# A change to a kernel

A Trainium2 kernel in raw Bass. Each change is traced through the code before it is run; then its result is given, and at the end why.

## The inputs

From the reference program:

~~~python
kernel_name = 'mk_dlrm_tower_d1_rec_r8_325c94'
~~~

The reference program's inputs, by name, type and shape:

~~~text
dense_ctx: float32 [2048, 16]
ids: int32 [2048, 40]
tbl_0: float32 [12500, 64]
tbl_1: float32 [1250, 64]
tbl_2: float32 [1250, 64]
tbl_3: float32 [125000, 64]
tbl_4: float32 [1250, 64]
tbl_5: float32 [12500, 64]
tbl_6: float32 [125000, 64]
tbl_7: float32 [1000, 64]
tbl_8: float32 [1000, 64]
tbl_9: float32 [125000, 64]
tbl_10: float32 [12500, 64]
tbl_11: float32 [1250, 64]
tbl_12: float32 [12500, 64]
tbl_13: float32 [1250, 64]
tbl_14: float32 [1000, 64]
tbl_15: float32 [1250, 64]
tbl_16: float32 [1250, 64]
tbl_17: float32 [1250, 64]
tbl_18: float32 [1250, 64]
tbl_19: float32 [1250, 64]
tbl_20: float32 [1000, 64]
tbl_21: float32 [1000, 64]
tbl_22: float32 [1250, 64]
tbl_23: float32 [1000, 64]
tbl_24: float32 [1250, 64]
tbl_25: float32 [12500, 64]
tbl_26: float32 [12500, 64]
tbl_27: float32 [1250, 64]
tbl_28: float32 [1250, 64]
tbl_29: float32 [12500, 64]
tbl_30: float32 [1250, 64]
tbl_31: float32 [1000, 64]
tbl_32: float32 [1000, 64]
tbl_33: float32 [1000, 64]
tbl_34: float32 [1000, 64]
tbl_35: float32 [1250, 64]
tbl_36: float32 [1250, 64]
tbl_37: float32 [1000, 64]
tbl_38: float32 [1000, 64]
tbl_39: float32 [1250, 64]
W_top1: float32 [796, 512]
b_top1: float32 [512]
W_top2: float32 [512, 256]
b_top2: float32 [256]
W_top3: float32 [256, 1]
L0_rec_W: float32 [780, 64, 64]
~~~

## The kernel

This version passes the check below.

~~~python
import concourse.bass as bass
import concourse.mybir as mybir
import numpy as np
from contextlib import ExitStack
B, F, D, DENSE = 2048, 40, 64, 16
N1, N2 = 512, 256
P128 = 128
GROUPS = 4
GB = B // GROUPS
TILES = GB // P128
PAIRS = F // 2
def unit_list():
    out = []
    for k in reversed(range(PAIRS)):
        out += [(k, jp) for jp in range(PAIRS - 1, k, -1)]
        if k % 2 == 0:
            out.append((k, k))
    return out
UNITS = unit_list()
NU = len(UNITS)
QUADS = NU // 2
ZT = 7
FIRST_QUADS = QUADS - 32 * (ZT // 2)
DENSE_ROW = 16
W_COLS = 2 * D
W_UNITS, W_SLOTS = 10, 3
W_LOADS = NU // W_UNITS
START = {}
for _n, (_k, _jp) in enumerate(UNITS):
    START.setdefault(_k, _n)
START[PAIRS - 1] = 0
def z_part(q):
    return (0, q) if q < FIRST_QUADS else (1 + (q - FIRST_QUADS) // 32, (q - FIRST_QUADS) % 32)
def part_end(p):
    return FIRST_QUADS + 32 * p
def z_place(block, half):
    part, at = z_part(block // 4)
    if part == 0:
        return 32 * (block % 4) + 2 * at + half, 0
    return 32 * (block % 4) + at, 2 * part - 1 + half
def unit_pairs(n):
    k, jp = UNITS[n]
    if k == jp:
        return [(0, 1, 2 * k, 2 * k + 1, False), (1, 0, 2 * k + 2, 2 * k + 3, True)]
    return [(b, h, 2 * k + b, 2 * jp + h, False) for b in range(2) for h in range(2)]
def z_slot(g, t):
    return ZT if t == 0 and g % 2 else t
U_SLOTS, P_SLOTS, STAGE_SLOTS = 3, 12, 6
BATCH = 2
PACE = 6.4
RAMP_UNITS, UNITS_PER_PAIR, PAIR_LEAD = 112, 10, 18
MLP_STEPS = N1 // P128 + N2 // P128 + 1
TOTAL = GROUPS * NU
def tr_at(m):
    g, r = divmod(m, PAIRS)
    if g == 0:
        first = START[PAIRS - 1 - r]
        return first - 0.5 + 0.01 * r if r < 9 else min(first - 4.5, PACE * m - 16)
    return RAMP_UNITS + UNITS_PER_PAIR * (m - PAIRS) + PAIR_LEAD + 0.3
def gather_after(m, i):
    if m < PAIRS:
        return 0
    return RAMP_UNITS + UNITS_PER_PAIR * (m - PAIRS) + i * UNITS_PER_PAIR // (2 * TILES)
def red_at(q):
    batch = 2 * q // BATCH
    return min((batch + 3) * BATCH - 0.5 + 0.0001 * (q % BATCH), TOTAL - 0.4 + 0.0001 * q)
def mlp_at(g, m):
    at = red_at((g + 1) * QUADS - 1)
    if g == GROUPS - 1:
        return at + 0.01 * (m + 1)
    return at + (m + 1) * BATCH + 0.1 + (BATCH if m >= 4 else 0) + (BATCH if m == 6 else 0)
def pe_order():
    steps = [(tr_at(m), ("tr", *divmod(m, PAIRS))) for m in range(GROUPS * PAIRS)]
    steps += [(n, ("main", *divmod(n, NU))) for n in range(TOTAL)]
    steps += [(red_at(q), ("red", *divmod(q, QUADS))) for q in range(GROUPS * QUADS)]
    steps += [(mlp_at(g, m), ("mlp", g, m)) for g in range(GROUPS) for m in range(MLP_STEPS)]
    return [s for _, s in sorted(steps, key=lambda x: x[0])]
PE_STEPS = pe_order()
U_USES = [s for s in PE_STEPS if s[0] != "red"]
U_AT = {s: k for k, s in enumerate(U_USES)}
ZP = 1 + ZT // 2
def act_order():
    steps = [(tr_at(m) + 0.001, ("v", *divmod(m, PAIRS))) for m in range(GROUPS * PAIRS)]
    steps += [(red_at(g * QUADS + part_end(p) - 1) + 0.001, ("z", g, p)) for g in range(GROUPS) for p in range(ZP)]
    steps += [(mlp_at(g, m) + 0.001, ("mlp", g, m)) for g in range(GROUPS) for m in range(MLP_STEPS)]
    return [s for _, s in sorted(steps, key=lambda x: x[0])]
def build(nc, ids, tables, dense_t, w_units, w1, b1, w2, b2, w3, y):
    fp32, i32 = mybir.dt.float32, mybir.dt.int32
    ALU = mybir.AluOpType
    ACT = mybir.ActivationFunctionType
    ctx = ExitStack()
    with ctx:
        def sb(name, shape, dt=fp32):
            return ctx.enter_context(nc.sbuf_tensor(name, shape, dt))
        def sem(name):
            return ctx.enter_context(nc.semaphore(name))
        V = sb("V", [P128, 2, PAIRS, GB])
        wf = sb("wf", [P128, W_SLOTS, W_UNITS * W_COLS])
        P = sb("P", [P128, P_SLOTS, 2, GB])
        z = sb("z", [P128, ZT + 1, GB])
        w1s = sb("w1s", [P128, ZT, N1])
        w2s = sb("w2s", [P128, N1 // P128, N2])
        w3s = sb("w3s", [P128, N2 // P128])
        b1s = sb("b1s", [P128, N1 // P128])
        b2s = sb("b2s", [P128, N2 // P128])
        h1 = sb("h1", [P128, N1 // P128, GB])
        h2 = sb("h2", [P128, N2 // P128, GB])
        ys = sb("ys", [P128, GB])
        stage = sb("stage", [P128, STAGE_SLOTS, TILES, P128])
        idx = sb("idx", [P128, GROUPS * TILES, F], i32)
        ident = sb("ident", [P128, P128])
        sel = sb("sel", [P128, 62])
        half = sb("half", [P128, 63])
        Ups = ctx.enter_context(nc.psum_tensor("Ups", [P128, U_SLOTS, 2, GB], fp32))
        Zps = ctx.enter_context(nc.psum_tensor("Zps", [P128, 2, GB], fp32))
        idx_loaded = sem("idx_loaded")
        consts_loaded = sem("consts_loaded")
        ident_zeroed = sem("ident_zeroed")
        ident_ready = sem("ident_ready")
        sel_zeroed = sem("sel_zeroed")
        sel_ready = sem("sel_ready")
        gathered = [sem(f"gathered{n}") for n in range(STAGE_SLOTS)]
        wf_loaded = [sem(f"wf_loaded{n}") for n in range(W_SLOTS)]
        dense_loaded = sem("dense_loaded")
        tr_done = sem("tr_done")
        main_done = sem("main_done")
        red_done = sem("red_done")
        mlp_done = sem("mlp_done")
        mul_done = sem("mul_done")
        v_done = sem("v_done")
        z_done = sem("z_done")
        mlp_out = sem("mlp_out")
        y_written = sem("y_written")
        block = ctx.enter_context(nc.Block())
        def wait(eng, s, value):
            if value > 0:
                eng.wait_ge(s, value)
        @block.sync
        def _(sp):
            sp.dma_start(idx[:, :, :], ids).then_inc(idx_loaded, 16)
            for c in range(GROUPS * W_LOADS):
                if c == W_SLOTS:
                    for dst, src in (
                        (w1s[:, :, :], w1),
                        (w2s[:, :, :], w2.rearrange("(k p) n -> p k n", p=P128)),
                        (w3s[:, :], w3),
                        (b1s[:, :], b1),
                        (b2s[:, :], b2),
                    ):
                        sp.dma_start(dst, src).then_inc(consts_loaded, 16)
                wait(sp, main_done, (c - W_SLOTS + 1) * W_UNITS)
                x = c % W_LOADS
                sp.dma_start(wf[:, c % W_SLOTS, :], w_units[:, x * W_UNITS * W_COLS:(x + 1) * W_UNITS * W_COLS]
                             ).then_inc(wf_loaded[c % W_SLOTS], 16)
            sp.wait_ge(y_written, 16 * GROUPS)
        @block.gpsimd
        def _(pool):
            pool.memset(ident[:, :], 0.0).then_inc(ident_zeroed, 1)
            pool.wait_ge(ident_zeroed, 1)
            pool.affine_select(out=ident[:, :], in_=ident[:, :], compare_op=ALU.not_equal, fill=1.0, base=0,
                               pattern=[[-1, P128]], channel_multiplier=1).then_inc(ident_ready, 1)
            pool.wait_ge(idx_loaded, 16)
            for m in range(GROUPS * PAIRS):
                g, r = divmod(m, PAIRS)
                wait(pool, tr_done, m - STAGE_SLOTS + 1)
                for t in range(TILES):
                    for f in range(2):
                        wait(pool, mul_done, gather_after(m, 2 * t + f))
                        field = 2 * (PAIRS - 1 - r) + f
                        pool.indirect_dma_start(
                            out=stage[:, m % STAGE_SLOTS, t, D * f:D * f + D], out_offset=None, in_=tables[field][:, :],
                            in_offset=bass.IndirectOffsetOnAxis(ap=idx[:, g * TILES + t, field:field + 1], axis=0),
                        ).then_inc(gathered[m % STAGE_SLOTS], 16)
        @block.scalar
        def _(act):
            for kind, g, x in act_order():
                if kind == "v":
                    m = g * PAIRS + x
                    slot = U_AT[("tr", g, x)] % U_SLOTS
                    act.wait_ge(tr_done, m + 1)
                    wait(act, mul_done, (g - 1) * NU)
                    act.copy(V[:, g % 2, PAIRS - 1 - x, :], Ups[:, slot, 0, :]).then_inc(v_done, 1)
                elif kind == "z":
                    act.wait_ge(red_done, g * QUADS + part_end(x))
                    if g and x:
                        act.wait_ge(mlp_done, (g - 1) * MLP_STEPS + 4)
                    if g > 1 and not x:
                        act.wait_ge(mlp_done, (g - 2) * MLP_STEPS + 4)
                    if x:
                        act.copy(z[:, 2 * x - 1:2 * x + 1, :], Zps[:, :, :]).then_inc(z_done, 1)
                    else:
                        act.copy(z[:, z_slot(g, 0), :], Zps[:, 0, :]).then_inc(z_done, 1)
                        act.wait_ge(z_done, g * ZP + 1)
                        act.dma_start(z[DENSE_ROW:DENSE_ROW + DENSE, z_slot(g, 0), :],
                                      dense_t[:, g * GB:(g + 1) * GB]).then_inc(dense_loaded, 16)
                else:
                    slot = U_AT[("mlp", g, x)] % U_SLOTS
                    if g == 0 and x == 0:
                        act.wait_ge(consts_loaded, 16 * 5)
                    act.wait_ge(mlp_done, g * MLP_STEPS + x + 1)
                    if x < 4:
                        act.activation(h1[:, x, :], Ups[:, slot, 0, :], ACT.Relu, bias=b1s[:, x:x + 1]
                                       ).then_inc(mlp_out, 1)
                    elif x < 6:
                        act.activation(h2[:, x - 4, :], Ups[:, slot, 0, :], ACT.Relu, bias=b2s[:, x - 4:x - 3]
                                       ).then_inc(mlp_out, 1)
                    else:
                        wait(act, y_written, 16 * g)
                        act.copy(ys[0:1, :], Ups[0:1, slot, 0, :]).then_inc(mlp_out, 1)
                        act.wait_ge(mlp_out, (g + 1) * MLP_STEPS)
                        act.dma_start(y[g * GB:(g + 1) * GB, :].rearrange("n o -> o n"), ys[0:1, :]
                                      ).then_inc(y_written, 16)
        @block.vector
        def _(dve):
            dve.memset(sel[:, :], 0.0).then_inc(sel_zeroed, 1)
            dve.wait_ge(sel_zeroed, 1)
            dve.memset(sel[0:D, 30:31], 1.0).then_inc(sel_ready, 1)
            dve.memset(sel[D:P128, 31:32], 1.0).then_inc(sel_ready, 1)
            dve.memset(half[:, :], 0.0).then_inc(sel_zeroed, 1)
            dve.wait_ge(sel_zeroed, 2)
            dve.memset(half[:, 31:32], 1.0).then_inc(sel_ready, 1)
            for n in range(TOTAL):
                g, x = divmod(n, NU)
                k, jp = UNITS[x]
                slot = U_AT[("main", g, x)] % U_SLOTS
                if k == jp:
                    v = V[:, g % 2, k:k + 2, :]
                else:
                    v = V[:, g % 2, jp:jp + 1, :].to_broadcast([P128, 2, GB])
                dve.wait_ge(main_done, n + 1)
                wait(dve, red_done, (n - P_SLOTS) // 2 + 1)
                dve.tensor_tensor(P[:, n % P_SLOTS, :, :], Ups[:, slot, :, :], v, ALU.mult).then_inc(mul_done, 1)
        @block.tensor
        def _(pe):
            pe.wait_ge(ident_ready, 1)
            pe.wait_ge(sel_ready, 3)
            def wait_slot(step):
                k = U_AT[step] - U_SLOTS
                if k < 0:
                    return
                kind, g, x = U_USES[k]
                if kind == "main":
                    pe.wait_ge(mul_done, g * NU + x + 1)
                elif kind == "tr":
                    pe.wait_ge(v_done, g * PAIRS + x + 1)
                else:
                    pe.wait_ge(mlp_out, g * MLP_STEPS + x + 1)
            for step in PE_STEPS:
                kind, g, x = step
                if kind != "red":
                    wait_slot(step)
                    slot = U_AT[step] % U_SLOTS
                if kind == "tr":
                    m = g * PAIRS + x
                    pe.wait_ge(gathered[m % STAGE_SLOTS], 16 * 2 * TILES * (m // STAGE_SLOTS + 1))
                    for t in range(TILES):
                        last = pe.transpose(Ups[:, slot, 0, P128 * t:P128 * (t + 1)], stage[:, m % STAGE_SLOTS, t, :],
                                            ident[:, :])
                    last.then_inc(tr_done, 1)
                elif kind == "main":
                    n = g * NU + x
                    k, jp = UNITS[x]
                    c, u = divmod(n, W_UNITS)
                    if u == 0:
                        pe.wait_ge(wf_loaded[c % W_SLOTS], 16 * (c // W_SLOTS + 1))
                    pe.wait_ge(v_done, g * PAIRS + PAIRS - k)
                    for strip in range(4):
                        for b in range(2):
                            rows, out = slice(D * b, D * b + D), slice(32 * strip, 32 * strip + 32)
                            pair = k + 1 if b and k == jp else k
                            at = u * W_COLS + 32 * strip
                            last = pe.matmul(Ups[out, slot, b, :], wf[rows, c % W_SLOTS, at:at + 32],
                                             V[rows, g % 2, pair, :], start=True, stop=True)
                    last.then_inc(main_done, 1)
                elif kind == "red":
                    part, at = z_part(x)
                    pe.wait_ge(mul_done, g * NU + 2 * x + 2)
                    if at == 0:
                        wait(pe, z_done, g * ZP + part)
                    for strip in range(4):
                        n = g * NU + 2 * x + strip // 2
                        out = slice(32 * strip, 32 * strip + 32)
                        start, stop = at == 0, x + 1 == part_end(part)
                        if part == 0:
                            last = pe.matmul(Zps[out, 0, :], sel[:, 30 - 2 * at:62 - 2 * at],
                                             P[:, n % P_SLOTS, strip % 2, :], start=start, stop=stop)
                            continue
                        for h in range(2):
                            rows = slice(D * h, D * h + D)
                            last = pe.matmul(Zps[out, h, :], half[rows, 31 - at:63 - at],
                                             P[rows, n % P_SLOTS, strip % 2, :], start=start, stop=stop)
                    last.then_inc(red_done, 1)
                elif x < 4:
                    if x == 0:
                        pe.wait_ge(consts_loaded, 16 * 5)
                        pe.wait_ge(dense_loaded, 16 * (g + 1))
                    for k in range(ZT):
                        if x == 0 and k in (0, ZT - 2):
                            pe.wait_ge(z_done, g * ZP + (ZP if k else ZP - 1))
                        last = pe.matmul(Ups[:, slot, 0, :], w1s[:, k, P128 * x:P128 * (x + 1)], z[:, z_slot(g, k), :],
                                         start=k == 0, stop=k == ZT - 1)
                    last.then_inc(mlp_done, 1)
                elif x < 6:
                    for k in range(4):
                        if x == 4:
                            pe.wait_ge(mlp_out, g * MLP_STEPS + k + 1)
                        last = pe.matmul(Ups[:, slot, 0, :], w2s[:, k, P128 * (x - 4):P128 * (x - 3)], h1[:, k, :],
                                         start=k == 0, stop=k == 3)
                    last.then_inc(mlp_done, 1)
                else:
                    for k in range(2):
                        pe.wait_ge(mlp_out, g * MLP_STEPS + 5 + k)
                        last = pe.matmul(Ups[0:1, slot, 0, :], w3s[:, k:k + 1], h2[:, k, :], start=k == 0, stop=k == 1)
                    last.then_inc(mlp_done, 1)
def kernel(**inputs):
    import concourse.bacc as bacc
    from concourse.bass_utils import run_bass_kernel_spmd
    W = np.asarray(inputs["L0_rec_W"])
    W1 = np.asarray(inputs["W_top1"])
    first = {}
    for i in range(F):
        first[i] = sum(F - 1 - a for a in range(i))
    wu = np.zeros((2, D, NU, 2, D), W.dtype)
    w1 = np.zeros((P128, ZT, N1), W1.dtype)
    for n in range(NU):
        for block, half, i, j, turned in unit_pairs(n):
            pair = first[i] + j - i - 1
            wu[block, :, n, half, :] = W[pair].T if turned else W[pair]
            row, tile = z_place(2 * n + block, half)
            w1[row, tile] = W1[pair]
    pairs = F * (F - 1) // 2
    w1[DENSE_ROW:DENSE_ROW + DENSE, 0] = W1[pairs:]
    arrays = {
        "ids": np.ascontiguousarray(np.asarray(inputs["ids"]).reshape(B // P128, P128, F).transpose(1, 0, 2)),
        "dense_t": np.ascontiguousarray(np.asarray(inputs["dense_ctx"]).T),
        "w_units": wu.reshape(P128, NU * W_COLS),
        "w1": w1,
        "b1": np.ascontiguousarray(np.asarray(inputs["b_top1"]).reshape(-1, P128).T),
        "w2": np.ascontiguousarray(inputs["W_top2"]),
        "b2": np.ascontiguousarray(np.asarray(inputs["b_top2"]).reshape(-1, P128).T),
        "w3": np.ascontiguousarray(np.asarray(inputs["W_top3"]).reshape(-1, P128).T),
    }
    for f in range(F):
        arrays[f"tbl_{f}"] = np.ascontiguousarray(inputs[f"tbl_{f}"])
    nc = bacc.Bacc("TRN2", target_bir_lowering=False, num_devices=1)
    t = {k: nc.dram_tensor(k, a.shape, mybir.dt.from_np(a.dtype), kind="ExternalInput").ap()
         for k, a in arrays.items()}
    y = nc.dram_tensor("y", [B, 1], mybir.dt.float32, kind="ExternalOutput").ap()
    build(nc, t["ids"], [t[f"tbl_{f}"] for f in range(F)], t["dense_t"], t["w_units"], t["w1"], t["b1"],
          t["w2"], t["b2"], t["w3"], y)
    r = run_bass_kernel_spmd(nc, [arrays], core_ids=[0])
    return r.results[0]["y"]
~~~

## The check

Each version is built for the chip and then run in the instruction-level simulator with its race detector on. The run must end, and the outputs must be finite and agree with the reference within bounds. A version can fail by a data race, a semaphore race, a deadlock, NaN or inf, wrong values, a read of memory that it has not written, or a refusal by the build. The simulator fills memory that was never written with NaN and refuses most reads of bytes that still belong to an earlier tile.

## Change 1, to the kernel above

~~~diff
--- before.py
+++ after.py
@@ -47,20 +47,20 @@
     return ZT if t == 0 and g % 2 else t
 U_SLOTS, P_SLOTS, STAGE_SLOTS = 3, 12, 6
 BATCH = 2
-PACE = 6.4
-RAMP_UNITS, UNITS_PER_PAIR, PAIR_LEAD = 112, 10, 18
+RAMP_UNITS, UNITS_PER_PAIR, PAIR_LEAD = 130, 10.4, 14.5
+RUN_PAIRS = 4
 MLP_STEPS = N1 // P128 + N2 // P128 + 1
 TOTAL = GROUPS * NU
 def tr_at(m):
     g, r = divmod(m, PAIRS)
     if g == 0:
         first = START[PAIRS - 1 - r]
-        return first - 0.5 + 0.01 * r if r < 9 else min(first - 4.5, PACE * m - 16)
+        return first - 0.5 + 0.01 * r if r < 9 else min(first - 4.5, 10.2 * r - 48)
     return RAMP_UNITS + UNITS_PER_PAIR * (m - PAIRS) + PAIR_LEAD + 0.3
 def gather_after(m, i):
     if m < PAIRS:
         return 0
-    return RAMP_UNITS + UNITS_PER_PAIR * (m - PAIRS) + i * UNITS_PER_PAIR // (2 * TILES)
+    return int(RAMP_UNITS + UNITS_PER_PAIR * (m - PAIRS + i / (2 * TILES)))
 def red_at(q):
     batch = 2 * q // BATCH
     return min((batch + 3) * BATCH - 0.5 + 0.0001 * (q % BATCH), TOTAL - 0.4 + 0.0001 * q)
@@ -114,6 +114,7 @@
         Ups = ctx.enter_context(nc.psum_tensor("Ups", [P128, U_SLOTS, 2, GB], fp32))
         Zps = ctx.enter_context(nc.psum_tensor("Zps", [P128, 2, GB], fp32))
         idx_loaded = sem("idx_loaded")
+        rested = sem("rested")
         consts_loaded = sem("consts_loaded")
         ident_zeroed = sem("ident_zeroed")
         ident_ready = sem("ident_ready")
@@ -131,6 +132,7 @@
         z_done = sem("z_done")
         mlp_out = sem("mlp_out")
         y_written = sem("y_written")
+        rest = ys[32:64, :]
         block = ctx.enter_context(nc.Block())
         def wait(eng, s, value):
             if value > 0:
@@ -160,6 +162,8 @@
             pool.affine_select(out=ident[:, :], in_=ident[:, :], compare_op=ALU.not_equal, fill=1.0, base=0,
                                pattern=[[-1, P128]], channel_multiplier=1).then_inc(ident_ready, 1)
             pool.wait_ge(idx_loaded, 16)
+            pool.wait_ge(ident_ready, 1)
+            rests = 0
             for m in range(GROUPS * PAIRS):
                 g, r = divmod(m, PAIRS)
                 wait(pool, tr_done, m - STAGE_SLOTS + 1)
@@ -171,6 +175,10 @@
                             out=stage[:, m % STAGE_SLOTS, t, D * f:D * f + D], out_offset=None, in_=tables[field][:, :],
                             in_offset=bass.IndirectOffsetOnAxis(ap=idx[:, g * TILES + t, field:field + 1], axis=0),
                         ).then_inc(gathered[m % STAGE_SLOTS], 16)
+                        if m >= RUN_PAIRS or (t, f) == (TILES - 1, 1):
+                            rests += 1
+                            pool.memset(rest, 0.0).then_inc(rested, 1)
+                            pool.wait_ge(rested, rests)
         @block.scalar
         def _(act):
             for kind, g, x in act_order():
~~~

### Trace

1. The diff, hunk by hunk.
   - Constants: `PACE` goes, `RAMP_UNITS, UNITS_PER_PAIR, PAIR_LEAD` become 130, 10.4, 14.5, and `RUN_PAIRS = 4` is new.
   - `tr_at`: group 0 uses `10.2 * r - 48`; later groups use the new constants. It sorts PE and ACT steps, so it touches Ups slots, `tr_done` and `v_done`.
   - `gather_after`: new `mul_done` thresholds on the Pool queue, for stage slots.
   - New semaphore `rested`.
   - New view `rest = ys[32:64, :]`.
   - Pool waits `ident_ready`, and `rests = 0` is added.
   - Pool gains a memset of `rest` and a wait after most gathers.

2. Sizes. `unit_list` gives 19-k units for each k, plus one when k is even: 190 + 10, so NU = 200, QUADS = 100, TOTAL = 800, FIRST_QUADS = 4, ZP = 4. START by r = 19-k: r0:0, r1:0, r2:2, r3:4, r4:8, r5:12, r6:18, r7:24, r8:32, r9:40, r10:50, r11:60, r12:72, r13:84, r14:98, r15:112, r16:128, r17:144, r18:162, r19:180.

3. Group 0 order. Does every transpose still come before the main that needs it? r < 9 is as before, ending at 31.58 for r = 8. r = 9 gives min(35.5, 43.8) = 35.5; r = 14 gives min(93.5, 94.8) = 93.5; r = 15 gives min(107.5, 105) = 105; r = 17 gives 125.4; r = 18 gives 135.6; r = 19 gives 145.8. Each is below its START, and they rise. Group 0's mains are served.

4. The seam between groups 0 and 1. `tr_at(19)` = 145.8, while `tr_at(20)` = 130 + 14.5 + 0.3 = 144.8. The transpose of m = 20 therefore sorts before that of m = 19, on PE and on ACT, although counts such as `act.wait_ge(tr_done, m + 1)` assume order. Does this hang or race? PE runs main 144, tr 20, main 145, a red at 145.5, tr 19, main 146. ACT reaches v(1,0) first and waits `tr_done` >= 21. PE gets to tr 19 without that copy: its `wait_slot` goes three uses back, to main 144, which is a `mul_done` wait; main 145 has k = 2 and needs only `v_done` >= 18. So `tr_done` reaches 21 and ACT makes both copies, bringing `v_done` to 21. Main 146 reuses the slot of tr 20 and waits `v_done` >= 21, so both copies are over. Main 148 reuses the slot of tr 19 with the weaker count 20, but it is issued after main 146's wait.

5. Stage slot reuse at that seam. Gather m = 25 writes slot 1, which m = 19 used, and waits `tr_done` >= 20. That count could be met by trs 0 to 18 and 20. Can it overwrite a tile still being read? The gather also waits `mul_done` >= int(130 + 52) = 182. Product 181 follows main 181, which PE issues after tr 19; the Trainium skill's TensorE page says matmuls start and complete in program order. In addition main 146's `v_done` wait of 21 rests on ACT's `tr_done` wait of 21. Ordered.

6. Gather thresholds against the transposes. The last gather of m waits for about 130 + 10.4(m-20) + 9.1 products, and its transpose sits at 14.8 past the same base. For m = 20: 139 products needed and mains up to 144 issued before it. For m = 79: base 743.6, threshold 752, transpose at 758.4. The products needed come from mains earlier in PE order, and the `tr_done` waits point at earlier trs. No cycle from this place.

7. The added memsets. `ys[32:64, :]` starts at partition 32, covers 32 partitions, lies in SBUF and is fp32, so it is ordinary for Pool. ACT writes and the output DMA reads only `ys[0:1, :]`, so the bytes are disjoint. Each memset increments `rested` by 1 and Pool waits for exactly the running count, so consecutive memsets are ordered and only one engine increments. The `ident_ready` wait comes after Pool's own increment and is met. The view adds no space.

8. Groups 1 to 3: the main waits `pe.wait_ge(v_done, g * PAIRS + PAIRS - k)`. The transposes of one group span 20 × 10.4 = 208 units, while a group of mains is 200 units. Does the lead survive? Transposes of group g sit at 144.8 + 208(g-1) + 10.4r, and the mains needing them at 200g + START.
   Group 1: r = 0: 144.8 < 200; r = 7: 217.6 < 224; r = 8: 228 < 232; r = 9: 238.4 < 240; r = 10: 248.8 < 250; r = 11: 259.2 < 260; r = 12: 269.6 < 272; r = 19: 342.4 < 380. All are in time, by as little as 0.8.

9. Group 2: base 352.8. r = 0: 352.8 < 400; r = 4: 394.4 < 408; r = 5: 404.8 < 412; r = 6: 415.2 < 418; r = 7: 352.8 + 72.8 = 425.6 against 400 + 24 = 424. The transpose comes later than its main.
   Check of START[12]: k = 18 takes units 0–1, 17 takes 2–3, 16 takes 4–7, 15 takes 8–11, 14 takes 12–17, 13 takes 18–23, so k = 12 begins at unit 24. Main n = 424 is `("main", 2, 24)`, with k = 12, and waits `v_done` >= 40 + 20 - 12 = 48.

10. Who could supply the 48th increment? `v_done` rises only in ACT's "v" branch, once per m. The entries sorted before 424 are m = 0 to 46, which gives 47. The 48th copy, v(2,7), waits `tr_done` >= 48; that transpose is on the PE queue at 425.6, behind main 424 and main 425. PE blocks at main 424 on a semaphore that only its own later instruction can release. The old formula gave 112 + 270 + 18.3 = 400.3 for m = 47, before 424, so the cycle is new. No schedule avoids it.

11. Anything met before main 424? The seam reordering closes, V half 0 is overwritten for group 2 only after `mul_done` >= 200, and z, red and MLP steps keep their relative placement formulas. Nothing unordered was found earlier.

12. Weighing: the only fault found is certain on every run: PE stops at main (2, 24), with `v_done` at most 47, and Vector, ACT and Pool then run dry behind it. The forecast is a deadlock.

Verdict before the run: it deadlocks (chance of passing: 2 in 100).

### Result

The version deadlocked.

~~~text
DeadlockException: Deadlock detected!
simulate(): machine quiescent with 37 timeline(s) still parked — deadlock:
  Core 0: PE waits for ACT, ACT waits for PE.
  Core 0: PE is stuck at I-13170 (Matmult, kernel.py:280): v_done (Sem122) is 47 and must be >= 48. ACT I-4090 (TensorCopy, kernel.py:190) would add 1, but comes 1 instruction after I-4089, where ACT is stuck; 32 more instructions would add to it.
  Core 0: ACT is stuck at I-4089 (EventSemaphore, just before kernel.py:190): tr_done (Sem117) is 47 and must be >= 48. PE I-13202 (Matmult, kernel.py:265) would add 1, bu
~~~

## Trying a fix

Steps 9 and 10 found it: PE's `v_done` 47 of 48 is main (2, 24); ACT's `tr_done` 47 of 48, before the cut, is v(2,7). The 10.4 is the fault: 208 units against `NU` = 200. A rate of 10 paces transposes and gathers together.

~~~diff
--- before.py
+++ after.py
@@ -48,5 +48,5 @@
 U_SLOTS, P_SLOTS, STAGE_SLOTS = 3, 12, 6
 BATCH = 2
-RAMP_UNITS, UNITS_PER_PAIR, PAIR_LEAD = 130, 10.4, 14.5
+RAMP_UNITS, UNITS_PER_PAIR, PAIR_LEAD = 130, 10, 14.5
 RUN_PAIRS = 4
 MLP_STEPS = N1 // P128 + N2 // P128 + 1
~~~

Transposes now sit at 144.8 + 200(g-1) + 10r, at least 5.2 units before their mains in groups 1 to 3. The last gather of m = 20 needs 138 products, below main 144. The 144.8 and 145.8 seam stays; main 146 waits for both copies, and gather 25 needs 180 products, issued after tr 19. No space changes. The remaining risk is a fault past unit 424, which the deadlock hid. Chance of passing: 90 in 100.

The patched version passed the check.

The run confirms that a rate of 10 ends the deadlock and that no second fault showed behind it; the patched version was not run on a chip. The patch cures the fault and adds no wait. It gives up the 10.4 spacing, while 130, 14.5, the group 0 formula and the memsets stay, though none was tested alone. Capping `tr_at` and `gather_after` together per group is another place, untested.

## Why change 1 failed

The rule comes from the code: a wait must not precede, on its own queue, the instruction its increment depends on. Before the change, 20 pairs at 10 units spanned exactly the 200 mains of a group, so the lead of each transpose over its first dependent main was the same in groups 1 to 3. The same waits would never be met on a chip, so it would hang there too (not run).

The trace in hindsight. The forecast was right. Step 9 decided it by the positions of transpose and main, and step 10 by showing that the missing `v_done` increment hangs on PE's own later transpose. The swapped order of m = 19 and m = 20 in step 4 remains in the patched version, since m = 20 stays at 144.8. That run reports nothing there, in line with the closure in steps 4 and 5, although gather 25 now waits for 180 products instead of 182. The memsets and `rested` waits of step 7 also remain and pass.

To carry over. When a change alters the spacing of producer steps in a statically sorted engine queue, multiply it by the steps per group and compare with the consumers' period. If it is longer, recompute the position of each producer against its first waiting consumer in the later groups too, since the first may still have room.
